# A change to a kernel

A Trainium2 kernel in Tile. Each change is traced through the code before it is run; then its result is given, and at the end why.

## The inputs

From the reference program:

~~~python
kernel_name = 'mk_adaln_attn_ffn_d2_seqx_r4_903e4a'
~~~

The reference program's inputs, by name, type and shape:

~~~text
x: float32 [8, 512, 256]
cond_1024: float32 [8, 256]
L0_cond_weight: float32 [1, 256, 256, 1]
L0_attn_adj_rows: int32 [32768]
L0_attn_adj_cols: int32 [32768]
L0_attn_adj_vals: float32 [32768]
L0_attn_wq: float32 [256, 64]
L0_attn_wk: float32 [256, 64]
L0_attn_wv_w: float32 [256, 256]
L0_attn_wv_b: float32 [256]
L0_attn_qkv_w: float32 [256, 1536]
L0_attn_out_w: float32 [512, 256]
L0_attn_out_b: float32 [256]
L0_attn_conv_w: float32 [8, 1, 33, 1]
L0_cond2_Wx: float32 [256, 1024]
L0_cond2_Wh: float32 [256, 1024]
L0_cond2_b: float32 [1024]
L0_ffn_Wq: float32 [256, 1024]
L0_ffn_bq: float32 [1024]
L0_ffn_Wk: float32 [256, 1024]
L0_ffn_bk: float32 [1024]
L0_ffn_Wv: float32 [256, 1024]
L0_ffn_bv: float32 [1024]
L0_ffn_Wr: float32 [256, 16]
L0_ffn_br: float32 [16]
L0_ffn_Wo: float32 [256, 256]
L0_ffn_bo: float32 [256]
L1_cond_base_up: float32 [256, 256]
L1_cond_base_down: float32 [256, 256]
L1_cond_ln_gamma: float32 [256]
L1_cond_ln_beta: float32 [256]
L1_cond_W1: float32 [256, 256]
L1_cond_bias1: float32 [256]
L1_cond_W2: float32 [256, 8192]
L1_cond_bias2: float32 [8192]
L1_attn_norm_weight: float32 [256]
L1_attn_w_qkv: float32 [3072, 256]
L1_attn_w_out: float32 [256, 1024]
L1_attn_persist_mem: float32 [16, 4, 64]
L1_cond2_Wx: float32 [256, 256]
L1_cond2_Wh: float32 [256, 256]
L1_cond2_b: float32 [256]
L1_ffn_gate_w: float32 [256, 16]
L1_ffn_gate_b: float32 [16]
L1_ffn_shared_wg: float32 [256, 128]
L1_ffn_shared_wu: float32 [256, 128]
L1_ffn_shared_wd: float32 [128, 256]
L1_ffn_experts_wg: float32 [16, 256, 128]
L1_ffn_experts_wu: float32 [16, 256, 128]
L1_ffn_experts_wd: float32 [16, 128, 256]
~~~

## The kernel

This version passes the check below. Parts that the changes do not touch are left out, as marked.

~~~python
from contextlib import ExitStack
import numpy as np
import concourse.bass as bass
import concourse.tile as tile
from concourse import mybir
from concourse.masks import make_causal_mask, make_identity
F32 = mybir.dt.float32
I32 = mybir.dt.int32
U32 = mybir.dt.uint32
AF = mybir.ActivationFunctionType
ALU = mybir.AluOpType
AX = mybir.AxisListType
PSUM = bass.MemoryType.PSUM
DRAM = bass.MemoryType.DRAM
P = 128
B = 8
S = 512
D = 256
# ... lines 19 to 21 left out
class State:
    def __init__(self, tc, inp, es):
        self.tc, self.nc, self.inp = tc, tc.nc, inp
        nc = self.nc
        c = es.enter_context(tc.tile_pool(name="const", bufs=1))
        self.ident = c.tile([P, P], F32, name="ident")
        make_identity(nc, self.ident)
# ... lines 29 to 39 left out
        with tc.tile_pool(name="c_ps", bufs=1, space=PSUM) as ps:
            pt = ps.tile([P, 2, B], F32, name="pt")
            for k in range(2):
                nc.tensor.transpose(pt[:, k, :], self.cond[:, k * P : (k + 1) * P], self.ident[:B, :B])
            nc.vector.tensor_copy(self.condT, pt)
            ph = ps.tile([P, 2, B], F32, name="ph")
            for k in range(2):
                nc.tensor.transpose(ph[:, k, :], condp[:, k * P : (k + 1) * P], self.ident[:B, :B])
            nc.vector.tensor_copy(self.h0T, ph)
    def pool(self, es, name, bufs=1, space=None):
        if space is None:
            return es.enter_context(self.tc.tile_pool(name=name, bufs=bufs))
        return es.enter_context(self.tc.tile_pool(name=name, bufs=bufs, space=space))
def bcast_rows(ap, parts, dims, offset=0):
    return bass.AP(ap.tensor, ap.offset + offset, [[0, parts]] + [list(d) for d in dims])
# ... lines 55 to 58 left out
def nystrom(K, dr, ps, pq, denseT, xgT):
    nc, inp = K.nc, K.inp
    ident, ones = K.ident, K.ones
    mm = nc.tensor.matmul
    H, PR, M = 8, 4, 64
    with ExitStack() as es:
        npool = K.pool(es, "n")
        big = K.pool(es, "n_big", 7)
        sp = K.pool(es, "n_s", 2)
# ... lines 68 to 77 left out
        nc.vector.tensor_reduce(
            pooled.rearrange("p c m -> p (c m)"),
            denseT.rearrange("p c b (m l) -> p (c b m) l", l=8),
            AX.X,
# ... lines 82 to 85 left out
        for dst, base, sc in ((qlT, 0, 1.0 / 64.0), (klT, 512, 1.0 / 8.0)):
            for pr in range(PR):
# ... lines 88 to 90 left out
                nc.scalar.activation(dst[:, pr, :], pl, AF.Copy, scale=sc)
        a2 = big.tile([P, PR, B, M], F32, name="a2", tag="big")
        G2 = PR * B
        st2 = npool.tile([P, PR, B], F32, name="st2")
        for pr in range(PR):
            p2 = ps.tile([P, B, M], F32, name="p2", tag="mm")
            for hh in range(2):
                r = slice(hh * 64, hh * 64 + 64)
                for b in range(B):
                    mm(p2[r, b, :], qlT[r, pr, b * M : (b + 1) * M], klT[r, pr, b * M : (b + 1) * M], start=True, stop=True)
            nc.vector.tensor_reduce(st2[:, pr, :], p2, AX.X, ALU.max)
            nc.vector.tensor_tensor(a2[:, pr], p2, st2[:, pr, :].unsqueeze(2).to_broadcast([P, B, M]), ALU.subtract)
        a2f = a2.rearrange("p r b m -> p (r b) m")
        s2 = npool.tile([P, G2], F32, name="s2")
        nc.scalar.activation(a2f, a2f, AF.Exp)
        nc.vector.tensor_reduce(s2, a2f, AX.X, ALU.add)
        nc.vector.reciprocal(s2, s2)
        nc.vector.tensor_tensor(a2f, a2f, s2.unsqueeze(2).to_broadcast([P, G2, M]), ALU.mult)
        mx = npool.tile([P, 2], F32, name="mx")
        nc.vector.memset(mx, 0.0)
        nc.vector.tensor_reduce(s2, a2f, AX.X, ALU.add)
        nc.vector.tensor_reduce(mx[:, 0:1], s2, AX.X, ALU.max)
# ... lines 113 to 117 left out
        for pr in range(PR):
            pc = pq.tile([2, S], F32, name="pc", tag="pq")
            mm(pc, halves, a2[:, pr].rearrange("p b m -> p (b m)"), start=True, stop=True)
            nc.vector.tensor_reduce(cm[:, pr : pr + 1], pc, AX.X, ALU.max)
        nc.vector.tensor_reduce(mx[0:2, 1:2], cm, AX.X, ALU.max)
        pm = pq.tile([1, 2, P], F32, name="pm", tag="pq")
        for i in range(2):
            nc.tensor.transpose(pm[:, i, :], mx[:, i : i + 1], ident)
        m12 = npool.tile([1, 2], F32, name="m12")
        nc.vector.tensor_reduce(m12, pm, AX.X, ALU.max)
        rsc = npool.tile([1, 1], F32, name="rsc")
        nc.vector.tensor_tensor(rsc, m12[:, 0:1], m12[:, 1:2], ALU.mult)
        nc.vector.reciprocal(rsc, rsc)
# ... lines 131 to 136 left out
        for dst, base, sc in ((qT, 0, 1.0 / 8.0), (kT, 512, 1.0)):
            for pr in range(PR):
# ... lines 139 to 141 left out
                nc.scalar.activation(dst[:, pr, :], pl, AF.Copy, scale=sc)
# ... lines 143 to 149 left out
        for pr in range(PR):
            p3 = ps.tile([P, S], F32, name="p3", tag="mm")
            for hh in range(2):
                r = slice(hh * 64, hh * 64 + 64)
                mm(p3[r, :], qlT[r, pr, 0:M], kT[r, pr, :], start=True, stop=True)
            nm = sp.tile([P, 1], F32, name="nm")
            sm = sp.tile([P, 1], F32, name="sm")
            e3 = sp.tile([P, S], F32, name="e3")
            nc.vector.tensor_reduce(nm, p3, AX.X, ALU.max, negate=True)
            nc.scalar.activation(e3, p3, AF.Exp, bias=nm, accum_out=sm)
            nc.vector.reciprocal(sm, sm)
            pt3 = ps.tile([P, 4, P], F32, name="pt3", tag="mm")
            for c in range(4):
                nc.tensor.transpose(pt3[:, c, :], e3[:, c * P : (c + 1) * P], ident)
# ... lines 164 to 170 left out
            nc.vector.tensor_scalar(kv[:, pr, :], pkv, sm, None, ALU.mult)
        eyes = npool.tile([P, PR, M], F32, name="eyes")
        for hh in range(2):
            r = slice(hh * 64, hh * 64 + 64)
            for pr in range(PR):
                nc.gpsimd.tensor_copy(eyes[r, pr, :], ident[r, r])
# ... lines 177 to 179 left out
        def pairs(lhs, rhs, name):
            po = ps.tile([P, PR, M], F32, name=name, tag="mm")
            for hh in range(2):
                r = slice(hh * 64, hh * 64 + 64)
                for pr in range(PR):
                    mm(po[r, pr, :], lhs[r, pr, :], rhs[r, pr, :], start=True, stop=True)
            return po
        X = npool.tile([P, PR, M], F32, name="X")
        nc.gpsimd.tensor_copy(X, a2[:, :, 0, :])
        pX = pairs(X, eyes, "pX")
# ... lines 190 to 194 left out
        nc.vector.tensor_scalar(ZT, X, rs, None, ALU.mult)
        for it in range(6):
# ... lines 197 to 200 left out
            nc.scalar.copy(YT, pyt)
# ... lines 202 to 211 left out
            nc.scalar.activation(ZT, pzt, AF.Copy, scale=0.25)
# ... lines 213 to 216 left out
        for c in range(4):
            a1 = sp.tile([P, PR, 2, M], F32, name="a1")
            mx1 = sp.tile([P, 2, PR], F32, name="mx1")
            for hh in range(2):
                r = slice(hh * 64, hh * 64 + 64)
# ... lines 222 to 224 left out
                nc.vector.tensor_reduce(mx1[:, hh, :], p1, AX.X, ALU.max)
# ... lines 226 to 228 left out
            nc.scalar.activation(a1f, a1f, AF.Exp)
            nc.vector.tensor_reduce(sm1, a1f, AX.X, ALU.add)
            nc.vector.reciprocal(sm1, sm1)
            nc.gpsimd.tensor_tensor(a1f, a1f, sm1.unsqueeze(2).to_broadcast([P, H, M]), ALU.mult)
            pt1 = ps.tile([P, PR, P], F32, name="pt1", tag="mm")
            for pr in range(PR):
                nc.tensor.transpose(pt1[:, pr, :], a1[:, pr].rearrange("p h m -> p (h m)"), ident)
            nc.scalar.copy(a1T[:, :, c * P : (c + 1) * P], pt1)
        oT = big.tile([P, PR, S], F32, name="oT", tag="big")
        for pr in range(PR):
            po = ps.tile([P, S], F32, name="po", tag="mm")
            for hh in range(2):
                r = slice(hh * 64, hh * 64 + 64)
                mm(po[r, :], W2[r, pr, :], a1T[r, pr, :], start=True, stop=False)
            for hh in range(2):
                r = slice(hh * 64, hh * 64 + 64)
                h = 2 * pr + hh
                for j in range(4):
                    lo, hi = max(0, j * P - 16), min(S, j * P + 144)
                    at = lo - (j * P - 16)
                    mm(po[r, lo:hi], v[:, j, h * 64 : h * 64 + 64], toep[:, h, at : at + hi - lo], start=False, stop=(j == 3))
            nc.scalar.copy(oT[:, pr, :], po)
        for dc in range(2):
            pg = ps.tile([P, S], F32, name="pg", tag="mm")
            for pr in range(PR):
                mm(pg, outw[:, pr, dc * P : (dc + 1) * P], oT[:, pr, :], start=(pr == 0), stop=(pr == PR - 1))
            nc.vector.tensor_scalar(xgT[:, dc, :], pg, K.cols[:, dc : dc + 1], None, ALU.add)
def l0_attention(K):
    nc, tc, inp = K.nc, K.tc, K.inp
    ident, ones, xT = K.ident, K.ones, K.xT
    mm = nc.tensor.matmul
    with ExitStack() as es:
        dp = K.pool(es, "a_d")
        dr = K.pool(es, "a_dram", 1, DRAM)
        ps = K.pool(es, "a_ps", 6, PSUM)
        pq = K.pool(es, "a_pq", 2, PSUM)
# ... lines 265 to 271 left out
        with tc.tile_pool(name="a_wt", bufs=1) as tp, tc.tile_pool(name="a_e", bufs=3) as ep:
            wT = load_kp(nc, tp, inp["weightT"], "wT", 256)
            for b in range(B):
                et = ep.tile([P, 2, 512], F32, name="et")
# ... lines 276 to 278 left out
                for dc in range(2):
                    pt = ps.tile([P, 2, 2, P], F32, name="pt", tag="mm")
                    for k in range(2):
                        for lh in range(2):
                            at = lh * 256 + dc * P
                            nc.tensor.transpose(pt[:, k, lh, :], et[:, k, at : at + P], ident)
                    nc.scalar.copy(
                        xT[:, dc, b, :].rearrange("p (k i lh) -> p k lh i", k=2, lh=2), pt
                    )
                wy = ep.tile([P, 2, 256], F32, name="wy")
                sq = ep.tile([P, 2, 256], F32, name="sq")
# ... lines 290 to 295 left out
                rdn = ep.tile([P, 256], F32, name="rdn")
                nc.scalar.activation(rdn, pss, AF.Sqrt, bias=eps)
                nc.vector.reciprocal(rdn, rdn)
                wn = ep.tile([P, 2, 256], F32, name="wn")
                for k in range(2):
                    nc.gpsimd.tensor_tensor(wn[:, k, :], wy[:, k, :], rdn, ALU.mult)
                for dc in range(2):
                    pd = ps.tile([P, 2, 256], F32, name="pd", tag="mm")
                    for lh in range(2):
                        at = lh * 256 + dc * P
                        for k in range(2):
                            mm(pd[:, lh, :], et[:, k, at : at + P], wn[:, k, :], start=(k == 0), stop=(k == 1))
                    nc.vector.tensor_copy(
                        denseT[:, dc, b, :].rearrange("p (o lh) -> p lh o", lh=2), pd
                    )
        wq = load_kp(nc, dp, inp["wq"], "wq", 64)
# ... lines 312 to 315 left out
        rows = xp.tile([P, NE], I32, name="rows")
        colsi = xp.tile([P, NE], I32, name="colsi")
# ... lines 318 to 320 left out
        half = xp.tile([P, NE], I32, name="half")
# ... lines 322 to 332 left out
        idx = xp.tile([P, NE], I32, name="idx")
# ... lines 334 to 342 left out
        sp = K.pool(es, "a_s", 2)
# ... lines 344 to 347 left out
        for dst, w, sc in ((q0, wq, 1.0 / 8.0), (k0, wk, 1.0)):
# ... lines 349 to 351 left out
            nc.scalar.activation(dst, pl, AF.Copy, scale=sc)
# ... lines 353 to 361 left out
        GR = 32
        for g in range(NE // GR):
            gs = slice(g * GR, (g + 1) * GR)
            for c in range(g * GR, (g + 1) * GR):
                nc.gpsimd.indirect_dma_start(
# ... lines 367 to 369 left out
                    in_offset=bass.IndirectOffsetOnAxis(ap=idx[:, c : c + 1], axis=0),
                )
            con = sp.tile([P, GR], F32, name="con")
            nc.vector.tensor_tensor(con, gath[:, gs], vals[:, gs], ALU.mult)
            ohh = sp.tile([P, GR, 32], F32, name="ohh")
            ohl = sp.tile([P, GR, 16], F32, name="ohl")
            nc.vector.tensor_tensor(ohh, rhi[:, gs].unsqueeze(2).to_broadcast([P, GR, 32]), iota.unsqueeze(1).to_broadcast([P, GR, 32]), ALU.is_equal)
            nc.vector.tensor_tensor(ohl, rlo[:, gs].unsqueeze(2).to_broadcast([P, GR, 16]), iota[:, 0:16].unsqueeze(1).to_broadcast([P, GR, 16]), ALU.is_equal)
# ... lines 378 to 388 left out
        nc.vector.tensor_reduce(nmA, alpha, AX.X, ALU.max, negate=True)
        nc.scalar.activation(alpha, alpha, AF.Exp, bias=nmA, accum_out=smA)
        nc.vector.reciprocal(smA, smA)
        nc.vector.tensor_scalar(alpha, alpha, smA, None, ALU.mult)
        for b in range(B):
# ... lines 394 to 397 left out
            for dc in range(2):
                pv = ps.tile([P, S], F32, name="pv", tag="mm")
                for k in range(2):
                    mm(pv, wvw[:, k, dc * P : (dc + 1) * P], denseT[:, k, b, :], start=(k == 0), stop=(k == 1))
                nc.vector.scalar_tensor_tensor(xl[:, dc, :], pv, K.cols[:, 2 + dc : 3 + dc], alpha, ALU.add, ALU.mult)
            nc.scalar.activation(sw, xl, AF.Sigmoid, scale=-1.0)
# ... lines 404 to 407 left out
            for dc in range(2):
                nc.vector.scalar_tensor_tensor(xT[:, dc, b, :], xl[:, dc, :], 2.0, xT[:, dc, b, :], ALU.mult, ALU.add)
def lstm(K, hT, work):
    nc, inp = K.nc, K.inp
    ident, xT = K.ident, K.xT
    mm = nc.tensor.matmul
# ... lines 414 to 416 left out
    with ExitStack() as es:
        wp = K.pool(es, "l_w")
        sp = K.pool(es, "l_s", 3)
        rp = K.pool(es, "l_r", 2)
        xp = K.pool(es, "l_xw", 2)
        psx = K.pool(es, "l_px", 1, PSUM)
        psg = K.pool(es, "l_pg", 1, PSUM)
        wx = load_kp(nc, wp, inp["lstm_wx"], "wx", 1024)
        wh = load_kp(nc, wp, inp["lstm_wh"], "wh", 1024, eng=nc.scalar)
        bias = wp.tile([P, 1024], F32, name="bias")
        nc.sync.dma_start(out=bias, in_=inp["lstm_b"].partition_broadcast(P))
        for t, f, fg in ((wx, 0.5, None), (bias, 0.5, None), (wh, 0.25, 0.5)):
            t5 = t if t is bias else t.rearrange("p k n -> p (k n)")
# ... lines 430 to 436 left out
        pick = ident.rearrange("p (b t) -> p t b", b=B)
# ... lines 438 to 441 left out
        X = sp.tile([P, 4, 64], F32, name="X", tag="X")
        nc.vector.memset(X[:, 3, :], 0.0)
        def project(t0):
            xw = xp.tile([P, 1024], F32, name="xw", tag="xw")
            px = psx.tile([P, 1024], F32, name="px", tag="px")
            xc = xp.tile([P, 2, P], F32, name="xc", tag="xc")
            for k in range(2):
                nc.gpsimd.tensor_copy(xc[:, k].rearrange("p (b t) -> p b t", b=B), xT[:, k, :, t0 : t0 + XB])
            yield xw
            for n in range(2):
                for k in range(2):
                    mm(px[:, n * 512 : n * 512 + 512], xc[:, k], wx[:, k, n * 512 : n * 512 + 512], start=(k == 0), stop=(k == 1))
                    yield
            for n in range(4):
                c = slice(n * 256, n * 256 + 256)
                nc.vector.tensor_tensor(xw[:, c], px[:, c], bias[:, c], ALU.add)
                yield
# ... lines 459 to 464 left out
        proj = project(0)
        xw = next(proj)
        for _ in proj:
            pass
        proj = iter(())
        nxt = None
        extra = work()
        ring = None
        seed(0, xw)
        for t in range(S):
            if t % RB == 0:
                last = ring
                ring = rp.tile([P, RB, 2, 32], F32, name="ring", tag="ring")
            a, o = pga[t % 2], pgo[t % 2]
            for dst, lo, hi in ((a, 0, 192), (o, 192, 256)):
                for k in range(2):
                    hp = h0[:, k, :] if t == 0 else (ring[:, t % RB - 1, k, 0:B] if t % RB else last[:, RB - 1, k, 0:B])
                    for j in range(4):
                        mm(dst[32 * j : 32 * j + B], hp, wh[:, k, j * 256 + lo : j * 256 + hi], start=False, stop=(k == 1))
            nc.scalar.activation(X[:, 0:3, :], a, AF.Tanh)
            to = sp.tile([P, 64], F32, name="to", tag="to")
            nc.scalar.activation(to, o, AF.Tanh)
            if t + 1 < S:
                if t % XB == 0 and t + XB < S:
                    proj = project(t + XB)
                    nxt = next(proj)
                next(proj, None)
                if t % XB == XB - 1:
                    xw = nxt
                seed(t + 1, xw)
            pr = sp.tile([P, 2, 64], F32, name="pr", tag="pr")
            STT(pr, X[:, 0:2, :], 1.0, X[:, 2:4, :], ALU.add, ALU.mult)
            X = sp.tile([P, 4, 64], F32, name="X", tag="X")
            STT(X[:, 3, :], pr[:, 1, :], 0.5, pr[:, 0, :], ALU.mult, ALU.add)
            th = sp.tile([P, 64], F32, name="th", tag="th")
            nc.scalar.activation(th, X[:, 3, :], AF.Tanh, scale=0.5)
            h = sp.tile([P, 64], F32, name="h", tag="h")
            STT(h, to, 1.0, th, ALU.add, ALU.mult)
            nc.vector.transpose(ring[:, t % RB].rearrange("p k b -> p (k b)"), h)
            if t % RB == RB - 1:
                nc.gpsimd.tensor_scalar(
                    hT[:, :, :, t - RB + 1 : t + 1], ring[:, :, :, 0:B].rearrange("p t k b -> p k b t"), 0.5, None, ALU.mult
                )
# ... lines 508 to 520 stand in the diff
    mm = nc.tensor.matmul
# ... lines 522 to 534 stand in the diff
        nc.sync.dma_start(out=br, in_=inp["moh_br"].partition_broadcast(B))
        hsum = wp.tile([P, 2, B], F32, name="hsum")
        nc.vector.tensor_reduce(hsum, hT, AX.X, ALU.add)
        pl = pj.tile([B, NH], F32, name="pl", tag="pj")
        for k in range(2):
            mm(pl, hsum[:, k, :], wr[:, k, :], start=(k == 0), stop=(k == 1))
        lg = wp.tile([B, NH], F32, name="lg")
        nc.vector.scalar_tensor_tensor(lg, pl, 1.0 / S, br, ALU.mult, ALU.add)
        nm = wp.tile([B, 1], F32, name="nm")
        sm = wp.tile([B, 1], F32, name="sm")
        nc.vector.tensor_reduce(nm, lg, AX.X, ALU.max, negate=True)
        nc.scalar.activation(lg, lg, AF.Exp, bias=nm, accum_out=sm)
        nc.vector.reciprocal(sm, sm)
        nc.vector.tensor_scalar(lg, lg, sm, None, ALU.mult)
        top = wp.tile([B, 8], F32, name="top")
        topi = wp.tile([B, 8], U32, name="topi")
        nc.vector.max(out=top, in_=lg)
        nc.vector.max_index(out=topi, in_max=top, in_values=lg)
        gi = wp.tile([B, 2, NA], F32, name="gi")
        nc.scalar.activation(gi[:, 0, :], top[:, 0:NA], AF.Exp)
        nc.vector.tensor_reduce(sm, gi[:, 0, :], AX.X, ALU.add)
        nc.vector.tensor_scalar(sm, sm, float(NH - NA), None, ALU.add)
        nc.vector.reciprocal(sm, sm)
        nc.vector.tensor_scalar(gi[:, 0, :], gi[:, 0, :], sm, None, ALU.mult)
        nc.vector.tensor_copy(gi[:, 1, :], topi[:, 0:NA])
        gd = wp.tile([B, B, 2, NA], F32, name="gd")
        for b in range(B):
            nc.vector.tensor_scalar(gd[:, b], gi, ident[0:B, b : b + 1], None, ALU.mult)
        pb = pj.tile([P, B, 2, NA], F32, name="pb", tag="pj")
# ... lines 564 to 574 stand in the diff
            r = slice(64 * f, 64 * f + 64)
# ... lines 576 to 592 stand in the diff
                        out=w[:, k, s, :],
                        out_offset=None,
# ... lines 595 to 616 stand in the diff
                    at = (2 * cc + c) * P
# ... lines 618 to 653 stand in the diff
        self.wqkv = wp.tile([P, 2, 3072], F32, name="wqkv")
        self.wout = wp.tile([P, 8, D], F32, name="wout")
        self.down = wp.tile([P, 2, D], F32, name="down")
        self.up = wp.tile([P, 2, D], F32, name="up")
        self.cos = wp.tile([P, S], F32, name="cos")
        self.sin = wp.tile([P, S], F32, name="sin")
        self.pmk = wp.tile([P, 4, 2, 4], F32, name="pmk")
        self.pmkd = wp.tile([P, 4, 2, 16], F32, name="pmkd")
        self.pmo = wp.tile([64, D], F32, name="pmo")
        self.mask = wp.tile([P, 4 + S], F32, name="mask")
        self.wd = K.pool(es, "t_dram", 1, DRAM).tile([B, 8192], F32, name="wd")
def adaptive_weights(K, T):
    nc, inp = K.nc, K.inp
    nc.sync.dma_start(out=T.wqkv, in_=inp["w_qkvT"].rearrange("(k p) n -> p k n", p=P))
    nc.sync.dma_start(out=T.wout, in_=inp["w_outT"].rearrange("(k p) n -> p k n", p=P))
    nc.sync.dma_start(out=T.down, in_=inp["base_down"].rearrange("(k p) n -> p k n", p=P))
    nc.sync.dma_start(out=T.up, in_=inp["base_upT"].rearrange("(k p) n -> p k n", p=P))
    for t, n in ((T.cos, "cos"), (T.sin, "sin"), (T.pmk, "pm_k"), (T.pmkd, "pm_kd")):
        nc.sync.dma_start(out=t, in_=inp[n])
    nc.gpsimd.memset(T.mask[:, 0 : 4 + S - P], 0.0)
    make_causal_mask(nc, T.mask[:, 4 + S - P : 4 + S], NEG)
    yield
    mm = nc.tensor.matmul
    with ExitStack() as es:
        wp = K.pool(es, "d_w")
        sp = K.pool(es, "d_s", 3)
        ps = K.pool(es, "d_ps", 2, PSUM)
        pmv = wp.tile([P, 8, 64], F32, name="pmv")
        nc.sync.dma_start(out=pmv, in_=inp["pm_v"])
        pp = ps.tile([64, D], F32, name="pp", tag="ps")
        for pr in range(8):
            mm(pp, pmv[:, pr, :], T.wout[:, pr, :], start=(pr == 0), stop=(pr == 7))
        nc.vector.tensor_copy(T.pmo, pp)
        w1 = load_kp(nc, wp, inp["ada_w1"], "w1", 256)
        gam = wp.tile([B, D], F32, name="gam")
        bet = wp.tile([B, D], F32, name="bet")
        nc.sync.dma_start(out=gam, in_=inp["ln_gamma"].partition_broadcast(B))
        nc.sync.dma_start(out=bet, in_=inp["ln_beta"].partition_broadcast(B))
        st = wp.tile([B, 2], F32, name="st")
        xm = wp.tile([B, D], F32, name="xm")
        sq = wp.tile([B, D], F32, name="sq")
        eps = wp.tile([B, 1], F32, name="eps")
        nc.vector.memset(eps, 1e-5)
        nc.vector.tensor_reduce(st[:, 0:1], K.cond, AX.X, ALU.add)
        nc.vector.tensor_scalar(st[:, 0:1], st[:, 0:1], 1.0 / D, None, ALU.mult)
        nc.vector.tensor_scalar(xm, K.cond, st[:, 0:1], None, ALU.subtract)
        nc.scalar.activation(sq, xm, AF.Square, accum_out=st[:, 1:2])
        nc.scalar.activation(st[:, 1:2], st[:, 1:2], AF.Sqrt, bias=eps, scale=1.0 / D)
        nc.vector.reciprocal(st[:, 1:2], st[:, 1:2])
# ... lines 703 to 706 left out
        pt = ps.tile([P, 2, B], F32, name="pt", tag="ps")
        for k in range(2):
            nc.tensor.transpose(pt[:, k, :], xm[:, k * P : (k + 1) * P], K.ident[:B, :B])
        nc.vector.tensor_copy(cT, pt)
        hT = wp.tile([P, 2, B], F32, name="hT")
        for m in range(2):
# ... lines 713 to 715 left out
            nc.scalar.activation(hT[:, m, :], ph, AF.Gelu, bias=K.cols[:, 6 + m : 7 + m])
        for n in range(16):
            c = slice(n * S, (n + 1) * S)
# ... lines 719 to 723 left out
            for k in range(2):
                mm(pw, hT[:, k, :], w2[:, k, :], start=(k == 0), stop=(k == 1))
# ... lines 726 to 729 left out
class Attention:
    def __init__(self, K, T, es):
        self.K, self.T, nc = K, T, K.nc
# ... lines 733 to 737 left out
        self.qp = K.pool(es, "t_q", 2)
        self.rp = K.pool(es, "t_r", 3)
        self.mp = K.pool(es, "t_m", 9)
        self.ep = K.pool(es, "t_e", 8)
        self.op = K.pool(es, "t_o", 5)
        self.sp = K.pool(es, "t_s", 4)
        self.pmm = K.pool(es, "t_pm", 2, PSUM)
        self.ptr = K.pool(es, "t_pt", 2, PSUM)
        self.psc = K.pool(es, "t_sc", 4, PSUM)
        self.y, self.hn, self.q, self.k, self.v = {}, {}, {}, {}, {}
        self.sm, self.eT, self.oT, self.pme = {}, {}, {}, {}
    def bank(self, shape, name):
        return self.pmm.tile(shape, F32, name=name, tag="mm")
    def adapt(self, b):
        K, T, nc, mm = self.K, self.T, self.K.nc, self.K.nc.tensor.matmul
# ... lines 753 to 769 left out
        K, nc, mm = self.K, self.K.nc, self.K.nc.tensor.matmul
# ... lines 771 to 777 left out
    def norm(self, b):
        K, nc, mm, y = self.K, self.K.nc, self.K.nc.tensor.matmul, self.y
# ... lines 780 to 785 left out
        nc.scalar.activation(rstd, pn, AF.Sqrt, bias=self.eps, scale=1.0 / D)
        nc.vector.reciprocal(rstd, rstd)
# ... lines 788 to 790 left out
    def rotated(self, b, g, i):
        K, T, nc, mm = self.K, self.T, self.K.nc, self.K.nc.tensor.matmul
        off = 4 * i
        t = self.qp.tile([P, 2, off + S], F32, name="kt" if i else "qt", tag="kt" if i else "qt")
# ... lines 795 to 798 left out
        for h in range(2):
            pp = self.bank([P, S], "pp")
            for k in range(2):
                mm(pp, T.wqkv[:, k, 0 : 2048].rearrange("p (i g h n) -> p i g h n", i=2, g=4, h=2)[:, i, g, h], self.hn[b][:, k, :], start=(k == 0), stop=(k == 1))
            a = self.rp.tile([P, S], F32, name="ra", tag="ra")
            r = self.rp.tile([P, S], F32, name="rr", tag="rr")
            nc.vector.tensor_tensor(a, pp, T.cos, ALU.mult)
            nc.vector.tensor_tensor(r, pp, T.sin, ALU.mult)
            A.append(a)
            R.append(r)
        nc.gpsimd.tensor_tensor(t[:, 0, off : off + S], A[0], R[1], ALU.subtract)
        nc.gpsimd.tensor_tensor(t[:, 1, off : off + S], A[1], R[0], ALU.add)
    def values(self, b, g):
        T, nc, mm = self.T, self.K.nc, self.K.nc.tensor.matmul
        v = self.v[b, g] = self.vp.tile([P, 4, D], F32, name="v", tag="v")
        for cc in range(2):
            pv = self.bank([P, 2, D], "pv")
            for i in range(2):
                at = (2 * cc + i) * P
                for k in range(2):
                    mm(pv[:, i, :], self.hn[b][:, k, at : at + P], T.wqkv[:, k, 2048 + g * D : 2048 + (g + 1) * D], start=(k == 0), stop=(k == 1))
            nc.scalar.copy(v[:, 2 * cc : 2 * cc + 2, :], pv)
    def scores(self, b, g, c):
        T, nc, mm = self.T, self.K.nc, self.K.nc.tensor.matmul
        q, k = self.q[b, g], self.k[b, g]
        n = (c + 1) * P
        w = 4 + n
        at = slice(c * P, n)
        lo = 4 if c == 3 else 0
        pe = [self.psc.tile([P, S], F32, name="pe", tag="pe") for _ in range(4)]
        for h in range(2):
            for a in range(4):
                r = slice(32 * a, 32 * a + 32)
                mm(pe[a][:, 0 : w - lo], q[r, h, at], k[r, h, lo:w], start=(h == 0), stop=(h == 1))
        sm = [self.mp.tile([P, 4 + S], F32, name="sm", tag="sm") for _ in range(4)]
        nm = self.sp.tile([P, 4], F32, name="nm", tag="nm")
        su = self.sp.tile([P, 4], F32, name="su", tag="su")
        if lo:
            pp = self.bank([P, 4, 4], "ppm")
            for h in range(2):
                mm(pp.rearrange("p a m -> p (a m)"), q[:, h, at], T.pmkd[:, g, h], start=(h == 0), stop=(h == 1))
            first = self.sp.tile([P, 4], F32, name="first", tag="first")
            for a in range(4):
                nc.vector.tensor_scalar(sm[a][:, 0:4], pp[:, a, :], -1.0 / 8.0, None, ALU.mult)
            nc.vector.tensor_reduce(first, pp, AX.X, ALU.max)
            nc.vector.tensor_scalar(first, first, -1.0 / 8.0, None, ALU.mult)
        for a in range(4):
            nc.vector.tensor_tensor_reduce(
                out=sm[a][:, lo:w], in0=pe[a][:, 0 : w - lo], in1=T.mask[:, S - n + lo : 4 + S], scale=-1.0 / 8.0,
                scalar=first[:, a : a + 1] if lo else 3.0e38, op0=ALU.add, op1=ALU.min, accum_out=nm[:, a : a + 1],
            )
            nc.scalar.activation(sm[a][:, 0:w], sm[a][:, 0:w], AF.Exp, bias=nm[:, a : a + 1], scale=-1.0, accum_out=su[:, a : a + 1])
        rc = self.sp.tile([P, 4], F32, name="rc", tag="rc")
        for a2 in range(2):
            nc.vector.reciprocal(rc[:, 2 * a2 : 2 * a2 + 2], su[:, 2 * a2 : 2 * a2 + 2])
            for a in (2 * a2, 2 * a2 + 1):
                nc.vector.tensor_scalar(sm[a][:, 0:w], sm[a][:, 0:w], rc[:, a : a + 1], None, ALU.mult)
        if g == 0:
            self.pme[b, c] = self.sp.tile([P, 16, 4], F32, name="pme", tag=f"pme{c}", bufs=2)
        for a in range(4):
            nc.gpsimd.tensor_copy(self.pme[b, c][:, 4 * g + a, :], sm[a][:, 0:4])
        self.sm[b, g, c] = sm
    def transposes(self, b, g, c):
        K, nc = self.K, self.K.nc
        sm = self.sm.pop((b, g, c))
        eT = self.eT[b, g, c] = []
        for a in range(4):
            pt = self.ptr.tile([P, 4, P], F32, name="pt", tag="pt")
            for j in range(c + 1):
                nc.tensor.transpose(pt[:, j, :], sm[a][:, 4 + j * P : 4 + (j + 1) * P], K.ident)
            t = self.ep.tile([P, 4, P], F32, name="eT", tag="eT")
            (nc.scalar.copy if a == 3 else nc.vector.tensor_copy)(t[:, 0 : c + 1, :], pt[:, 0 : c + 1, :])
            eT.append(t)
    def average(self, b, g, c):
        nc, mm = self.K.nc, self.K.nc.tensor.matmul
        eT, v = self.eT.pop((b, g, c)), self.v[b, g]
        if c == 0:
            self.oT[b, g] = self.op.tile([P, 2, S], F32, name="oT", tag="oT")
        po = self.bank([P, 2, P], "po")
        for pr in range(2):
            for j in range(c + 1):
                for f in range(2):
                    a = 2 * pr + f
                    mm(po[64 * f : 64 * f + 64, pr, :], v[:, j, 64 * a : 64 * a + 64], eT[a][:, j, :], start=(j == 0), stop=(j == c))
        nc.scalar.copy(self.oT[b, g][:, :, c * P : (c + 1) * P], po)
    def output(self, b, dc):
        K, T, nc, mm = self.K, self.T, self.K.nc, self.K.nc.tensor.matmul
        if dc == 0:
            pt = self.bank([64, 4, P], "ptm")
            for c in range(4):
                nc.tensor.transpose(pt[:, c, :], self.pme.pop((b, c)).rearrange("p h m -> p (h m)"), K.ident)
            self.eM = self.yp.tile([64, S], F32, name="eM")
            nc.vector.tensor_copy(self.eM, pt.rearrange("p c q -> p (c q)"))
        o = slice(dc * P, dc * P + P)
        px = self.bank([P, S], "px")
        for g in range(4):
            for pr in range(2):
                mm(px, T.wout[:, 2 * g + pr, o], self.oT[b, g][:, pr, :], start=(g == 0 and pr == 0), stop=False)
        mm(px, T.pmo[:, o], self.eM, start=False, stop=True)
        nc.vector.tensor_tensor(K.xT[:, dc, b, :], px, K.xT[:, dc, b, :], ALU.add)
def l1_attention(K, T):
    with ExitStack() as es:
# ... lines 901 to 906 left out
        A.values(0, 0)
        units = [(b, g, c) for b in range(B) for g in range(4) for c in range(4)]
        for n in range(len(units) + 2):
            if n < len(units):
                b, g, c = units[n]
                A.scores(b, g, c)
                nb, ng = (b, g + 1) if g < 3 else (b + 1, 0)
                if nb < B:
                    if c == 0:
                        A.rotated(nb, ng, 1)
                    elif c == 1:
                        A.rotated(nb, ng, 0)
                    elif c == 2:
                        A.values(nb, ng)
                if c == 3 and g < 3 and b + 1 < B:
                    (A.adapt, A.residual, A.norm)[g](b + 1)
            if 0 < n <= len(units):
                A.transposes(*units[n - 1])
            if n > 1:
                A.average(*units[n - 2])
                b, g, c = units[n - 2]
                if b and g == 0 and c < 2:
                    A.output(b - 1, c)
        for dc in range(2):
            A.output(B - 1, dc)
# ... lines 932 to 935 left out
def rnn_project(K, M, t0):
    nc, mm = K.nc, K.nc.tensor.matmul
# ... lines 938 to 941 left out
    px = M.psx.tile([P, D], F32, name="px", tag="px")
    for k in range(2):
        mm(px, xc[:, k], M.wx[:, k, :], start=(k == 0), stop=(k == 1))
        yield
    M.nxt = M.xp.tile([P, D], F32, name="xw", tag="xw")
    nc.vector.tensor_tensor(M.nxt, px, M.rbias, ALU.add)
    yield
def rnn_seed(K, M, t):
    pick = K.ident.rearrange("p (b t) -> p t b", b=B)
# ... lines 951 to 953 left out
    nc, mm = K.nc, K.nc.tensor.matmul
    at = t % RB
# ... lines 956 to 983 left out
def moe_block(K, M, t0):
    nc = K.nc
    mm = nc.tensor.matmul
# ... lines 987 to 989 left out
    pr = M.pgu.tile([P, 4, NE], F32, name="pr", tag="gu")
# ... lines 991 to 1008 left out
    nc.vector.reciprocal(rs, rs)
# ... lines 1010 to 1017 left out
    for e in (NE, *range(NE)):
        ph = []
        for w in (M.wg, M.wu):
# ... lines 1021 to 1023 left out
            ph.append(p_)
# ... lines 1025 to 1029 left out
        for cc in range(2):
            pd = M.pd.tile([P, 2, D], F32, name="pd", tag="pd")
            for i in range(2):
                c = slice((2 * cc + i) * P, (2 * cc + i + 1) * P)
                mm(pd[:, i, :], a[:, c], M.wd[:, e, :], start=True, stop=(e != NE))
                if e == NE:
                    for k in range(2):
                        mm(pd[:, i, :].rearrange("p (j k r) -> p k j r", j=4, k=2)[:, k], hx[:, k, c], K.ident, start=False, stop=(k == 1))
# ... lines 1038 to 1047 left out
def rnn_moe(K, out):
    nc, inp = K.nc, K.inp
    with ExitStack() as es:
        wp = K.pool(es, "m_w")
# ... lines 1052 to 1073 left out
        M.sp = K.pool(es, "m_s", 3)
# ... lines 1075 to 1077 left out
        M.psx = K.pool(es, "m_px", 1, PSUM)
        psg = K.pool(es, "m_pg", 1, PSUM)
# ... lines 1080 to 1083 left out
        for _ in rnn_project(K, M, 0):
# ... lines 1085 to 1087 left out
        M.pgu = K.pool(es, "m_gu", 3, PSUM)
        M.pd = K.pool(es, "m_pd", 2, PSUM)
        work = iter(())
        for t0 in range(0, S, TB):
# ... lines 1092 to 1095 left out
            for _ in work:
# ... lines 1097 to 1099 left out
        for _ in work:
            pass
NAMES = [
    "x", "cond", "cond_p", "cols", "weightT", "qkv_w", "out_w", "wq", "wk", "wv_w", "conv", "rows", "cols_i", "vals",
# ... lines 1104 to 1109 left out
def two_layers_kernel(tc, *args):
    inp, out = dict(zip(NAMES, args)), args[-1]
    with ExitStack() as es:
        K = State(tc, inp, es)
        l0_attention(K)
        with ExitStack() as e1:
            T = Layer1(K, e1)
            with tc.tile_pool(name="hT", bufs=1) as hp:
                hT = hp.tile([P, 2, B, S], F32, name="hT")
                lstm(K, hT, lambda: adaptive_weights(K, T))
                routed_heads(K, hT)
# ... lines 1121 to 1128 left out
def lay_out(i):
    i = {k: np.asarray(v) for k, v in i.items()}
    F = FEATURES
# ... lines 1132 to 1151 left out
    for pr in range(8):
# ... lines 1153 to 1157 left out
    return dict(
# ... lines 1159 to 1173 left out
        wq=i["L0_attn_wq"][F],
# ... lines 1175 to 1209 left out
def kernel(**inputs):
# ... lines 1211 to 1215 left out
    for name in NAMES:
        a = np.ascontiguousarray(laid[name])
        arrays[f"in_{name}_dram"] = a
        args.append(nc.dram_tensor(f"in_{name}_dram", a.shape, mybir.dt.from_np(a.dtype), kind="ExternalInput").ap())
    args.append(nc.dram_tensor("out_0_dram", (B, S, D), F32, kind="ExternalOutput").ap())
# ... lines 1221 to 1224 left out
~~~

## The check

Each version is built for the chip and then run in the instruction-level simulator with its race detector on. The run must end, and the outputs must be finite and agree with the reference within bounds. A version can fail by a data race, a semaphore race, a deadlock, NaN or inf, wrong values, a read of memory that it has not written, or a refusal by the build. The simulator fills memory that was never written with NaN and refuses most reads of bytes that still belong to an earlier tile. Tile gives a tile its slot at its first write; tiles of one tag take their slots in the order in which the code first writes them, while other ready work may be reordered; a deadlock over slots is found when the kernel is built. The race detector takes semaphore waits and drains, with what follows from them, as order. Queue order serves between TensorE's matmuls and transposes, except in the row-tile case below; on another engine it does not order a compute instruction's write after an earlier compute instruction's read, whatever the distance. It also counts as data races, when nothing orders them, two engines on one PSUM bank and 32-partition quadrant, reads included; two matmuls from different row tiles of one tiling mode into one bank and quadrant; and two Pool instructions in which different Q7 cores both read or both write the same 16 partitions, the cores being counted from each operand's start partition. A wait on an engine's compute instruction covers its earlier compute instructions. Most reads of SBUF or PSUM bytes last written under another tensor's name are refused, padding included.

## Change 1, to the kernel above

~~~diff
--- before.py
+++ after.py
@@ -508,13 +508,6 @@
                 next(extra, None)
         for _ in extra:
             pass
-def inv_diag(K, sp, sums, name):
-    nc = K.nc
-    rc = sp.tile([P, 1], F32, name=name + "_r", tag="rc")
-    nc.vector.reciprocal(rc, sums)
-    dg = sp.tile([P, P], F32, name=name + "_d", tag="dg")
-    nc.gpsimd.tensor_scalar(dg, K.ident, rc, None, ALU.mult)
-    return dg
 def routed_heads(K, hT):
     nc, inp = K.nc, K.inp
     ident, ones, xT = K.ident, K.ones, K.xT
@@ -522,13 +515,14 @@
     NH, NA = 16, 4
     with ExitStack() as es:
         wp = K.pool(es, "f_w")
-        gp = K.pool(es, "f_g", 3)
+        gp = K.pool(es, "f_g", 2)
         qp = K.pool(es, "f_q", 2)
+        mp = K.pool(es, "f_m", 9)
+        ep = K.pool(es, "f_e", 8)
         sp = K.pool(es, "f_s", 4)
         pj = K.pool(es, "f_pj", 2, PSUM)
-        psc = K.pool(es, "f_sc", 3, PSUM)
+        psc = K.pool(es, "f_sc", 4, PSUM)
         ptr = K.pool(es, "f_tr", 2, PSUM)
-        pso = K.pool(es, "f_o", 1, PSUM)
         wo = load_kp(nc, wp, inp["moh_wo"], "wo", 256)
         wr = load_kp(nc, wp, inp["moh_wr"], "wr", NH)
         br = wp.tile([B, NH], F32, name="br")
@@ -564,11 +558,12 @@
         mm(pb.rearrange("p b i n -> p (b i n)"), ones[0:B, :], gd.rearrange("p b i n -> p (b i n)"), start=True, stop=True)
         gb = wp.tile([P, B, 2, NA], F32, name="gb")
         nc.vector.tensor_copy(gb, pb)
-        g2 = wp.tile([P, B, NA], F32, name="g2")
-        ng2 = wp.tile([P, B, NA], F32, name="ng2")
-        nc.vector.tensor_tensor(g2, gb[:, :, 0, :], gb[:, :, 0, :], ALU.mult)
-        nc.vector.tensor_scalar(ng2, g2, -1.0 / 8.0, None, ALU.mult)
-        nc.vector.tensor_scalar(g2, g2, 1.0 / 8.0, None, ALU.mult)
+        gs = wp.tile([P, B, 2], F32, name="gs")
+        for a in range(NA):
+            r = slice(32 * a, 32 * a + 32)
+            nc.vector.tensor_copy(gs[r], gb[r, :, :, a])
+        gq = wp.tile([P, B], F32, name="gq")
+        nc.vector.scalar_tensor_tensor(gq, gs[:, :, 0], 1.0 / 8.0, gs[:, :, 0], ALU.mult, ALU.mult)
         gh = wp.tile([P, B, 2, 2], F32, name="gh")
         g4 = gb.rearrange("p b i (r f) -> p b i r f", f=2)
         for f in range(2):
@@ -576,17 +571,24 @@
             nc.vector.tensor_copy(gh[r], g4[r, :, :, :, f])
         pcol = wp.tile([P, 2], F32, name="pcol")
         nc.gpsimd.iota(pcol, [[P, 2]], base=0, channel_multiplier=1, allow_small_or_imprecise_dtypes=True)
-        pmod = wp.tile([P, 1], F32, name="pmod")
-        nc.vector.tensor_copy(pmod[0:64], pcol[0:64, 0:1])
-        nc.vector.tensor_scalar(pmod[64:128], pcol[64:128, 0:1], -64.0, None, ALU.add)
+        pmod = wp.tile([P, 2], F32, name="pmod")
+        for a in range(4):
+            r = slice(32 * a, 32 * a + 32)
+            nc.vector.tensor_scalar(pmod[r, 0:1], pcol[r, 0:1], -64.0 * (a // 2), None, ALU.add)
+            nc.vector.tensor_scalar(pmod[r, 1:2], pcol[r, 0:1], -32.0 * a, None, ALU.add)
         wof = wp.tile([P, B, 2, NA], I32, name="wof")
         for k in range(2):
             nc.vector.tensor_scalar(wof[:, :, k, :], gb[:, :, 1, :], float(D), pcol[:, k : k + 1], ALU.mult, ALU.add)
-        bof = wp.tile([P, B, 2], I32, name="bof")
-        nc.vector.tensor_scalar(bof, gh[:, :, 1, :], 64.0, pmod, ALU.mult, ALU.add)
-        for b in range(B):
+        bof = wp.tile([P, B, 4], I32, name="bof")
+        nc.vector.tensor_scalar(bof[:, :, 0], gs[:, :, 1], 64.0, pmod[:, 1:2], ALU.mult, ALU.add)
+        pm32 = wp.tile([P, 1], F32, name="pm32")
+        nc.vector.tensor_scalar(pm32, pmod[:, 1:2], 32.0, None, ALU.add)
+        nc.vector.tensor_scalar(bof[:, :, 1], gs[:, :, 1], 64.0, pm32, ALU.mult, ALU.add)
+        nc.vector.tensor_scalar(bof[:, :, 2:4], gh[:, :, 1, :], 64.0, pmod[:, 0:1], ALU.mult, ALU.add)
+        W, Q, V, SM, ET, OT = {}, {}, {}, {}, {}, {}
+        def gather(b):
             w = gp.tile([P, 2, NA, 192], F32, name="w", tag="w")
-            bs = gp.tile([P, 2, 3], F32, name="bs", tag="bs")
+            bs = gp.tile([P, 4, 3], F32, name="bs", tag="bs")
             for k in range(2):
                 for s in range(NA):
                     nc.gpsimd.indirect_dma_start(
@@ -595,22 +597,42 @@
                         in_=inp["moh_w"],
                         in_offset=bass.IndirectOffsetOnAxis(ap=wof[:, b, k, s : s + 1], axis=0),
                     )
-            for pr in range(2):
+            for i in range(4):
                 nc.gpsimd.indirect_dma_start(
-                    out=bs[:, pr, :],
+                    out=bs[:, i, :],
                     out_offset=None,
                     in_=inp["moh_b"],
-                    in_offset=bass.IndirectOffsetOnAxis(ap=bof[:, b, pr : pr + 1], axis=0),
+                    in_offset=bass.IndirectOffsetOnAxis(ap=bof[:, b, i : i + 1], axis=0),
                 )
-            qk = qp.tile([P, 2, 2, S], F32, name="qk", tag="qk")
-            for pr in range(2):
+            W[b] = w, bs
+        def prepare(b):
+            w, bs = W[b]
+            wr_ = gp.tile([P, 2, 2, 2, P], F32, name="wq", tag="wq")
+            for k in range(2):
                 for i in range(2):
-                    pp = pj.tile([P, S], F32, name="pp", tag="pj")
-                    for f in range(2):
-                        for k in range(2):
-                            mm(pp[64 * f : 64 * f + 64, :], w[:, k, 2 * pr + f, 64 * i : 64 * i + 64], hT[:, k, b, :], start=(k == 0), stop=(k == 1))
-                    nc.scalar.activation(qk[:, pr, i, :], pp, AF.Identity, bias=bs[:, pr, i : i + 1])
-            v = qp.tile([P, 4, NA, 64], F32, name="v", tag="v")
+                    nc.gpsimd.tensor_copy(
+                        wr_[:, k, i].rearrange("p h (s r) -> p h s r", s=NA),
+                        w[:, k, :, 64 * i : 64 * i + 64].rearrange("p s (h r) -> p h s r", h=2),
+                    )
+            bg = gp.tile([P, 4], F32, name="bg", tag="bg", bufs=3)
+            nc.vector.tensor_scalar(bg[:, 0:2], bs[:, 0:2, 0], gq[:, b : b + 1], None, ALU.mult)
+            nc.vector.tensor_tensor(bg[:, 2:4], bs[:, 2:4, 2], gh[:, b, 0, :], ALU.mult)
+            W[b] = w, bs, wr_, bg
+        def project(b, i):
+            w, bs, wr_, bg = W[b]
+            if i == 0:
+                Q[b] = qp.tile([P, 2, 2, S], F32, name="qk", tag="qk")
+            for h in range(2):
+                pp = pj.tile([P, S], F32, name="pp", tag="pj")
+                for k in range(2):
+                    mm(pp, wr_[:, k, i, h], hT[:, k, b, :], start=(k == 0), stop=(k == 1))
+                if i == 0:
+                    nc.scalar.activation(Q[b][:, i, h, :], pp, AF.Identity, bias=bg[:, h : h + 1], scale=gq[:, b : b + 1])
+                else:
+                    nc.scalar.activation(Q[b][:, i, h, :], pp, AF.Identity, bias=bs[:, h, 1:2])
+        def values(b):
+            w = W[b][0]
+            v = V[b] = qp.tile([P, 4, NA, 64], F32, name="v", tag="v")
             for cc in range(2):
                 pv = pj.tile([P, 2, NA, 64], F32, name="pv", tag="pj")
                 for c in range(2):
@@ -618,36 +640,78 @@
                     for k in range(2):
                         mm(pv[:, c], hT[:, k, b, at : at + P], w[:, k, :, 128:192], start=(k == 0), stop=(k == 1))
                 nc.vector.tensor_copy(v[:, 2 * cc : 2 * cc + 2], pv)
-            oT = qp.tile([P, 2, S], F32, name="oT", tag="oT")
+        def scores(b, c):
+            pe = [psc.tile([P, S], F32, name="pe", tag="pe") for _ in range(NA)]
+            for h in range(2):
+                for a in range(NA):
+                    r = slice(32 * a, 32 * a + 32)
+                    mm(pe[a], Q[b][r, 0, h, c * P : (c + 1) * P], Q[b][r, 1, h, :], start=(h == 0), stop=(h == 1))
+            nm = sp.tile([P, NA], F32, name="nm", tag="nm")
+            su = sp.tile([P, NA], F32, name="su", tag="su")
+            rc = sp.tile([P, NA], F32, name="rc", tag="rc")
+            sm = SM[b, c] = [mp.tile([P, S], F32, name="sm", tag="sm") for _ in range(NA)]
+            for a in range(NA):
+                nc.vector.tensor_reduce(nm[:, a : a + 1], pe[a], AX.X, ALU.max, negate=True)
+                nc.scalar.activation(sm[a], pe[a], AF.Exp, bias=nm[:, a : a + 1], accum_out=su[:, a : a + 1])
+            for a2 in range(2):
+                nc.vector.reciprocal(rc[:, 2 * a2 : 2 * a2 + 2], su[:, 2 * a2 : 2 * a2 + 2])
+                for a in (2 * a2, 2 * a2 + 1):
+                    nc.vector.tensor_scalar(sm[a], sm[a], rc[:, a : a + 1], None, ALU.mult)
+        def transposes(b, c):
+            sm = SM.pop((b, c))
+            ET[b, c] = []
+            for a in range(NA):
+                pt = ptr.tile([P, 4, P], F32, name="pt", tag="pt")
+                for j in range(4):
+                    nc.tensor.transpose(pt[:, j, :], sm[a][:, j * P : (j + 1) * P], ident)
+                t = ep.tile([P, 4, P], F32, name="eT", tag="eT")
+                (nc.scalar.copy if a % 2 else nc.vector.tensor_copy)(t, pt)
+                ET[b, c].append(t)
+        def average(b, c):
+            eT, bg = ET.pop((b, c)), W[b][3]
+            if c == 0:
+                OT[b] = qp.tile([P, 2, S], F32, name="oT", tag="oT")
+            po = pj.tile([P, 2, P], F32, name="po", tag="pj")
             for pr in range(2):
-                po = pso.tile([P, S], F32, name="po", tag="po")
-                for f in range(2):
-                    s = 2 * pr + f
-                    r = slice(64 * f, 64 * f + 64)
-                    eT = qp.tile([P, 4, S], F32, name="eT", tag="eT")
-                    for c in range(4):
-                        pe = psc.tile([P, S], F32, name="pe", tag="pe")
-                        mm(pe, qk[r, pr, 0, c * P : (c + 1) * P], qk[r, pr, 1, :], start=True, stop=True)
-                        mx = sp.tile([P, 1], F32, name="mx", tag="mx")
-                        nb = sp.tile([P, 1], F32, name="nb", tag="nb")
-                        su = sp.tile([P, 1], F32, name="su", tag="su")
-                        e = sp.tile([P, S], F32, name="e", tag="e")
-                        nc.vector.tensor_reduce(mx, pe, AX.X, ALU.max)
-                        nc.vector.tensor_tensor(nb, mx, ng2[:, b, s : s + 1], ALU.mult)
-                        nc.scalar.activation(e, pe, AF.Exp, bias=nb, scale=g2[:, b, s : s + 1], accum_out=su)
-                        dg = inv_diag(K, sp, su, "dg")
-                        pt = ptr.tile([P, 4, P], F32, name="pt", tag="pt")
-                        for n in range(4):
-                            mm(pt[:, n, :], e[:, n * P : (n + 1) * P], dg, start=True, stop=True)
-                        nc.vector.tensor_copy(eT[:, :, c * P : (c + 1) * P], pt)
-                    for n in range(4):
-                        mm(po[r, :], v[:, n, s, :], eT[:, n, :], start=(n == 0), stop=(n == 3))
-                nc.vector.tensor_scalar(oT[:, pr, :], po, bs[:, pr, 2:3], gh[:, b, 0, pr : pr + 1], ALU.add, ALU.mult)
+                for j in range(4):
+                    for f in range(2):
+                        a = 2 * pr + f
+                        mm(po[64 * f : 64 * f + 64, pr, :], V[b][:, j, a, :], eT[a][:, j, :], start=(j == 0), stop=(j == 3))
+            for pr in range(2):
+                nc.scalar.activation(OT[b][:, pr, c * P : (c + 1) * P], po[:, pr, :], AF.Identity, bias=bg[:, 2 + pr : 3 + pr], scale=gh[:, b, 0, pr : pr + 1])
+        def output(b):
             for dc in range(2):
                 px = pj.tile([P, S], F32, name="px", tag="pj")
                 for pr in range(2):
-                    mm(px, wo[:, pr, dc * P : (dc + 1) * P], oT[:, pr, :], start=(pr == 0), stop=(pr == 1))
+                    mm(px, wo[:, pr, dc * P : (dc + 1) * P], OT[b][:, pr, :], start=(pr == 0), stop=(pr == 1))
                 nc.vector.scalar_tensor_tensor(xT[:, dc, b, :], px, K.cols[:, 4 + dc : 5 + dc], xT[:, dc, b, :], ALU.add, ALU.add)
+        gather(0)
+        prepare(0)
+        gather(1)
+        project(0, 0)
+        project(0, 1)
+        values(0)
+        units = [(b, c) for b in range(B) for c in range(4)]
+        for n in range(len(units) + 2):
+            if n < len(units):
+                b, c = units[n]
+                scores(b, c)
+                if b + 1 < B:
+                    if c == 0:
+                        prepare(b + 1)
+                    elif c == 3:
+                        values(b + 1)
+                    else:
+                        project(b + 1, c - 1)
+                if c == 3 and b + 2 < B:
+                    gather(b + 2)
+            if 0 < n <= len(units):
+                transposes(*units[n - 1])
+            if n > 1:
+                b, c = units[n - 2]
+                average(b, c)
+                if c == 3:
+                    output(b)
 class Layer1:
     def __init__(self, K, es):
         wp = K.pool(es, "t_w")
~~~

### Trace

1. The diff, hunk by hunk.
 - `inv_diag` is deleted, with its tags `rc` and `dg` in the caller's pool.
 - Pools: `gp` goes from 3 to 2; `mp` (9) and `ep` (8) are new in SBUF; `psc` goes from 3 to 4; `pso` is gone.
 - `g2`/`ng2` are replaced by `gs` (gate and index per 32-partition group) and `gq`.
 - `pmod` becomes two columns, `bof` four columns, and `pm32` is new.
 - `gather`, `prepare`, `project` and `values` use tags `w`, `bs`, `wq`, `bg`, `qk`, `v`.
 - `scores`, `transposes`, `average` and `output` use tags `pe`, `sm`, `nm`, `su`, `rc`, `pt`, `eT`, `pj`, `oT`.
 - A pipelined driver runs over 32 units.

2. Deleted names. In the printed code, the uses of `inv_diag`, `g2`, `ng2` and `pso` are all within the removed lines. Whether a left-out line calls `inv_diag` is not shown. The printed softmaxes normalise in other ways. `wr_` does not overwrite `wr`.

3. PSUM space. `pj` 2, `psc` 4 and `ptr` 2 make 8 banks, and there are 8. The `lstm` pools sit in an `ExitStack` that has closed, and `Layer1` holds only SBUF and DRAM. `pv` is 2*4*64*4 = 2048 bytes, `pe` is 2048, and `po` is 1024 padded to a bank. It fits exactly.

4. SBUF space, per partition.
 - `xT` 32768, `hT` 32768.
 - The `t_w` tiles: 24576+8192+2048*4+128+512+1024+2064 = 44688.
 - `gp`: 2*(6144+48+4096), plus `bg`, about 20.7 KB.
 - `qp`: 2*(8192+4096+4096) = 32768.
 - `mp`: 9*2048 = 18432; `ep`: 8*2048 = 16384.
 - `wo` 2048, and a few KB of small tiles.

 The sum is near 203,000 bytes against about 212,900. The constants (`ident`, `ones`, `cond` and the like) add a few KB, some of them unprinted. The old pools took about 78 KB here and the new ones about 88 KB. The total stays under by more than 5 KiB on the printed tiles.

5. Gate and index tiles. `nc.vector.tensor_copy(gs[r], gb[r, :, :, a])` for a=0..3 fills partitions 0-31, 32-63, 64-95 and 96-127, so all 128 are written. Then `gq` = gate*gate/8, which is the old `g2` for head a on group a. `gh` is still written by the context loop over f.
 `pmod[r, 0]` subtracts 0, 0, 64, 64, giving p mod 64; `pmod[r, 1]` subtracts 0, 32, 64, 96, giving p mod 32. `bof` columns 0 and 1 are head*64 + p mod 32, plus 0 or 32; columns 2:4 are the old formula. For p=100, a=3: column 1 is 64*head3 + 4 + 32, which is dimension 36 of head 3. The largest index is 15*64+63, within the same rows as before. These VectorE operands have one tensor input or inputs starting at the same partition, so the two-quadrant hazard of the Trainium skill's page on VectorE does not arise. Closed.

6. Weight regrouping. Is the order right? The destination `wr_[:, k, i]` splits as `h (s r)`, with s=4 and r=32. The source `w[:, k, :, 64i:64i+64]` splits `(h r)` into strides s 192, h 32, r 1. Column 32s+r of half h is thus head s, dimension 32h+r. The product puts head a on partitions 32a..32a+31, matching `gq`, `bs[:, h, ...]` and the slice `r` in `scores`. The copy has three free dims, runs SBUF to SBUF on Pool, and has both operands starting at partition 0, so each core stays on its own partitions. Closed.

7. Algebra. Q gets `gq*pp + bg`, with `bg = bs[...,0]*gq`, so gq*(q+bq); K gets k+bk. The sum over h=0,1 gives g²/8 times the old `pe`. `nm` is the negated maximum, and `exp(pe+nm)` divided by the sum equals the old softmax. For the output, `gh*po + bs[...,2]*gh` equals `(po+bv)*gh`, the old expression. `bs[:, 2:4, 2]` rows are p mod 64 of head 2*pr+f, matching `po[64 * f ...]`. Agreement holds.

8. `scores` on PE. Four row tiles (K=32) write four `pe` tiles, one bank each, so no bank receives two row tiles at once. For h=0 `start=True`, for h=1 `stop=True`, each in its own bank, so no group's bits are cleared by another. When a bank passes to the next unit, the new write waits for the release, that is for the `tensor_reduce` and `activation` readers, which themselves followed the old matmuls. Do VectorE and ScalarE read one `pe` bank together? The activation takes `bias=nm[:, a : a + 1]`, written by the reduce of the same bank, so it follows. Closed.

9. `average`. Interleaved f=0 and f=1 groups land in quadrants 0-1 and 2-3, and the Trainium skill's PSUM page says zero regions are per bank and quadrant. The pr=1 start clears bits of pr=0 only after that group is finished, and its data stay. Could ScalarE read `po[:, 0, :]` while PE writes `po[:, 1, :]`? All matmuls precede both activations in the code, and Tile serialises two engines on a bank of one tensor. Closed. In `transposes`, one copy follows all four transposes.

10. Slots by hand.
 - `sm` (9): at iteration n, `scores(n)` runs before `transposes(n-1)`, so 8 are live. Unit n=2 needs tiles 8 to 11: tile 8 is free, and 9 to 11 take tiles 0 to 2 of unit 0, released at n=1.
 - `eT` (8): `transposes(n-1)` coexists with unit n-2, 8 live; unit n-3 was averaged at n-1. For n=33 no new `eT` is written.
 - `w`, `bs` (2): `gather(b+2)` comes at unit (b,3); the last reads of b are `values(b)` at (b-1,3) and `project(b,1)` at (b-1,2).
 - `wq` (2): `prepare(b+1)` reuses b-1, last read before.
 - `bg` (3): `average(b,3)` reads at n=4b+5; `prepare(b+2)` at n=4b+4 takes a third slot; `prepare(b+3)` at 4b+8 comes later.
 - `qk` (2): `project(b+1,0)` follows `scores(b-1,3)`.
 - `v` (2): `values(b+1)` at n=4b+3 reuses b-1, last read at 4b+1.
 - `oT` (2): b+2 begins long after `output(b)`.

 No first write waits on a later reader. Closed.

11. `pj` (2): every `pp`, `pv`, `po` and `px` is evacuated right after its matmuls, before the tile after next. No cycle.

12. Order of reads. `gather(1)` precedes `prepare(1)` at n=0; `project(1,0)`, `project(1,1)` and `values(1)` come at n=1, 2, 3; `scores(1,0)` at n=4. At b=7 the guards `b + 1 < B` and `b + 2 < B` stop the prefetches. `sm`, `eT`, `wr_`, `Q[b]` (i and h both) and `OT[b]` (four c, two pr) are fully written before they are read. `su[:, 0:2]` is read after the accumulator outputs of a=0 and 1, an edge that Tile tracks. Nothing is unwritten.

13. Operand legality. ScalarE takes PSUM inputs with [P,1] scale and bias in fp32. Pool touches only SBUF. `tensor_reduce` with `negate=True` is a form the kernel already has. The indirect gathers keep a [P,1] index and full rows.

14. Weighing. The riskiest new access is the row-tiled `mm(pe[a], ...)` across four banks; it is closed by one tile per row group with `psc` at 4. Next is the `bg` lifetime, closed by `bufs=3`. The residue is unprinted constants in the space sum and a hidden user of `inv_diag`. The forecast is that the version passes.

Verdict before the run: it passes the check (chance of passing: 88 in 100).

### Result

The version passed the check. It also gave the right result on a Trainium2 chip.

## Why change 1 passed

A near version deadlocked:

~~~text
DeadlockException: Deadlock detected!
Tile bg_22553 (needed by I-22554, InstTensorScalarPtr from kernel.py::618) is waiting for a slot of tag 'bg' (without tag= or offset=, a tile's tag is its name) of pool 'f_g' (bufs=2); all of that tag's slots are held by bg_22113, bg_22222.
Tile bs_23241 (needed by I-23268, InstDMACopy from kernel.py::601) is waiting for a slot of tag 'bs' (without tag= or offset=, a tile's tag is its name) of pool 'f_g' (bufs=2); all of that tag's slots are held by bs_22431, bs_22836.
[cut]
~~~

From that version to this one:

~~~diff
--- before.py
+++ after.py
@@ -615,5 +615,5 @@
                         w[:, k, :, 64 * i : 64 * i + 64].rearrange("p s (h r) -> p h s r", h=2),
                     )
-            bg = gp.tile([P, 4], F32, name="bg", tag="bg")
+            bg = gp.tile([P, 4], F32, name="bg", tag="bg", bufs=3)
             nc.vector.tensor_scalar(bg[:, 0:2], bs[:, 0:2, 0], gq[:, b : b + 1], None, ALU.mult)
             nc.vector.tensor_tensor(bg[:, 2:4], bs[:, 2:4, 2], gh[:, b, 0, :], ALU.mult)
~~~

The risky place is the lifetime of `bg`. `prepare(b)` writes it, `project(b, 0)` reads `bias=bg[:, h : h + 1]`, and `average(b, 3)` reads it last, through `bg[:, 2 + pr : 3 + pr]`. `prepare(b + 2)` runs at n=4b+4, but `average(b, 3)` runs at n=4b+5, so three batches' tiles are live.

With `bufs=3` the next reuse is `prepare(b + 3)` at n=4b+8, after that last reader.

The near version had two slots. Its message says that `bg_22553`, first written by `I-22554`, a tensor-scalar, waits on `bg_22113` and `bg_22222`. That instruction matches `nc.vector.tensor_scalar(bg[:, 0:2], ...)`, likely of batch 2, with batches 0 and 1 holding the slots.

From the code, the likely cycle closes through `pj`. At n=4b+5, `project(b + 2, 0)` fills both `pj` slots with `pp` tiles whose evacuation needs the waiting `bg`; the `po` of `average(b, 3)` comes behind them in that tag, so the old `bg` is never released. The waiting `bs_23241` is likely a consequence.

The deciding rule is the stated slot order: tiles of one tag are first written in code order, and a slot frees only after its last reader.

The trace in hindsight. Step 10 decided it: "`prepare(b+2)` at n=4b+4 takes a third slot" against `average(b,3)` at n=4b+5, which recounts correctly and is what the near version's message shows. Step 11 closed `pj` without noting that the evacuation of `pp` depends on `bg`, the link that likely closes the near version's cycle. Step 4's margin leaned on constants in left-out lines, and step 2 left a hidden caller of `inv_diag` open; the pass settles both. Step 14 put the row-tiled `mm(pe[a], ...)` ahead of `bg`; the near run shows only the `bg` risk.

To carry over. When a loop is software-pipelined across batches, count for each tag with one tile per batch how many later batches take their first write before the oldest batch's last reader, add the oldest batch itself, and compare that with `bufs`. A small side tile can outlive the weights prepared with it.
